# A change to a kernel

A Trainium2 kernel in raw Bass. Each change is traced through the code before it is run; then its result is given, and at the end why.

## The inputs

The reference program's inputs, by name, type and shape:

~~~text
L0_attn_x: float32 [4, 1024, 256]
L0_attn_in_proj_w: float32 [2176, 256]
L0_attn_conv_w: float32 [1024, 1, 4]
L0_attn_conv_b: float32 [1024]
L0_attn_A_param: float32 [16, 64, 64]
L0_attn_ln_w: float32 [1024]
L0_attn_ln_b: float32 [1024]
L0_attn_out_proj_w: float32 [256, 1024]
L0_ffn_router_weight: float32 [16, 256]
L0_ffn_e_bias: float32 [16]
L0_ffn_gate_w: float32 [16, 128, 256]
L0_ffn_up_w: float32 [16, 128, 256]
L0_ffn_down_w: float32 [16, 256, 128]
L0_ffn_sh_gate_w: float32 [256, 256]
L0_ffn_sh_up_w: float32 [256, 256]
L0_ffn_sh_down_w: float32 [256, 256]
~~~

## The kernel

This version passes the check below. Parts that the changes do not touch are left out, as marked.

~~~python
from contextlib import ExitStack
import concourse.bass as bass
from concourse import mybir
P = 128
D = 256
KT = D // P
TOK = 4096
TILE = 512
SUB = TILE // P
NT = TOK // TILE
E = 16
SH = 2
# ... lines 13 to 15 left out
NB = TOK // P
# ... lines 17 to 19 left out
GB = [SUB * n for n in GT]
GMAX = max(GB)
NP = NB // 2
PAIR0 = [2 * t for t in TILE0]
RP = [(4 * n + E) // 4 * 2 for n in GB]
XG_OF = (0, 1, 0)
# ... lines 26 to 31 stand in the diff
PER = 6
WORDS = [(2 * n + PER - 1) // PER for n in RP]
LOGITS = ((0, 0), (1, 0), (0, 2 * P))
ROUND = 8388608.0
# ... lines 36 to 41 left out
HALF = P // 2
# ... lines 43 to 55 left out
def pairs_of_tiles(eng, body):
    for par in range(2):
        body(par, par)
    with eng.Fori(1, NT // 2 - 1) as i:
        for par in range(2):
            body(i * 2 + par, par)
    for par in range(2):
        body(NT - 2 + par, par)
def more(t, ahead):
    return not isinstance(t, int) or t + ahead < NT
def combine_at(g, b):
    return (12 if g == 0 else 4) + 8 * b // 5
def ffn_events():
# ... lines 69 to 78 left out
    for g in range(NG):
        for i in range(RP[g]):
            yield "routed", (g, i)
    for r in (2, 3, 12, 13, 14, 15, 10, 11):
        yield "shared", r
UNITS_OF = {"route": 0, "both": SH, "shared": SH, "routed": 1}
EVENTS = list(ffn_events())
OUTPUTS = [(kind, n) for kind, n in EVENTS if kind != "route"]
def ffn_block(nc, ctx, whole, consts, label, src, dst, scratch, w, shared_sems, nth):
    ident, upper, ones_m = consts["ident"], consts["upper"], consts["ones"]
    def sb(name, shape, dt=F32):
        return ctx.enter_context(nc.sbuf_tensor(f"{label}_{name}", shape, dt))
# ... lines 91 to 103 left out
    wd = sb("wd", [P, NU, D])
    wr = sb("wr", [P, KT, E])
    xn = sb("xn", [P, NB, D])
    xin = sb("xin", [P, NT, SUB, D])
    xq = sb("xq", [P, XQ, SUB, D])
    gbuf = sb("gbuf", [P, GBUF, 4, D])
    yo = sb("yo", [P, YO, TILE])
    xT = sb("xT", [P, 2, TILE])
    sg = sb("sg", [P, 2, 2 * P])
    h = sb("h", [P, 2, 2 * P])
    hT = sb("hT", [P, 4, 2 * P])
    blank = gbuf[:, 0]
# ... lines 116 to 121 stand in the diff
    rstd = sb("rstd", [P, NT, SUB])
    nbias = sb("nbias", [P, NT, SUB])
    score_of = [sb("score0", [P, GMAX * E]), sb("score1", [P, GMAX * E])]
    sc_of = sb("sc", [P, GMAX * E])
# ... lines 126 to 151 left out
    small_in = sem("small_in")
# ... lines 153 to 155 left out
    x_in = sems("x_in", NT)
    q_in = sems("q_in", XQ)
    var_ready = sem("var_ready")
    rstd_ready = sem("rstd_ready")
    nbias_ready = sem("nbias_ready")
    xn_ready = sem("xn_ready")
    xT_in_psum = sem("xT_in_psum")
# ... lines 163 to 185 left out
    stored = sem("stored")
    chain = sem("chain")
    xg = [scratch["xg"][XG_OF[g]] for g in range(NG)]
# ... lines 189 to 193 left out
    at_event = {e: k for k, e in enumerate(EVENTS)}
# ... lines 195 to 198 left out
    EARLY = {(g + 1, i): t for g, i, t in EARLY if i < RP[g + 1]}
    AT_END = [t for t in (4, 1, 6, 5, 7) if t not in EARLY.values()]
    ROUTES = [(k, n) for k, (kind, n) in enumerate(EVENTS) if kind in ("route", "both")]
    COUNT_AT = [("both", 4), ("shared", 0), ("routed", (0, 5))]
    PACK_AT = [("both", 6), ("routed", (0, 1)), ("routed", (0, 9))]
# ... lines 204 to 206 left out
    def routed_before(g):
        return sum(RP[0:g])
    def quad_no(g, q):
        return routed_before(g) // 2 + q
# ... lines 211 to 222 left out
    def routed_units(j):
        return sum(kind == "routed" for kind, _, _, _ in UNITS[0:j])
# ... lines 225 to 231 left out
    def _(sp):
# ... lines 233 to 236 left out
        def fill(g):
            for q in range(RP[g] // 2):
                sp.dma_start(xg_v[g][q], blank).then_inc(filled[g], 16)
        def load_quad(g, q):
# ... lines 241 to 243 left out
            if load >= XQ:
                old = load - XQ
                og = max(i for i in range(NG) if quad_no(i, 0) <= old)
                sp.wait_ge(xT_in_psum, at_event["routed", (og, 2 * (old - quad_no(og, 0)) + 1)] + 1)
            sp.dma_start(xq[:, load % XQ], xg_v[g][q]).then_inc(q_in[load % XQ], 16)
        def store_y(g, i):
            n = routed_before(g) + i
# ... lines 251 to 253 left out
        def store_tile(t):
# ... lines 255 to 257 left out
            sp.dma_start(dst_v[t], xin[:, t]).then_inc(stored, 16)
        sp.dma_start(wr[:], w["router"]).then_inc(small_in, 16)
        sp.dma_start(bias[:], w["e_bias"].partition_broadcast(P)).then_inc(small_in, 16)
        for t in range(NT):
            sp.dma_start(xin[:, t], src_v[t]).then_inc(x_in[t], 16)
# ... lines 263 to 270 left out
        for q in range(XQ):
            load_quad(0, q)
        for g in range(2):
            for i in range(RP[g]):
                store_y(g, i)
                if i % 2 == 0:
                    if XQ + i // 2 < RP[g] // 2:
                        load_quad(g, XQ + i // 2)
                    else:
                        load_quad(g + 1, XQ + i // 2 - RP[g] // 2)
                if (g, i) in EARLY:
                    store_tile(EARLY[g, i])
        for i in range(RP[2]):
            store_y(2, i)
            if i % 2 == 0 and XQ + i // 2 < RP[2] // 2:
                load_quad(2, XQ + i // 2)
# ... lines 287 to 290 left out
        sp.wait_ge(stored, 16 * NT)
    @block.gpsimd
    def _(pool):
        G = nc.gpsimd
        pool.wait_ge(consts["ready"], consts["count"])
        G.memset(half_neg[:], -0.5).then_inc(init_done, 1)
# ... lines 297 to 301 left out
        for g in range(NG):
            G.memset(seg[g][:, :, 0:1], 0.0).then_inc(init_done, 1)
        pool.wait_ge(init_done, 1 + 2 * NG + fresh)
# ... lines 305 to 311 stand in the diff
                                     oob_is_err=False).then_inc(scattered[g], 16)
        def scatter_group(g):
            pool.wait_ge(rows_ready, g + 1)
# ... lines 315 to 321 stand in the diff
                    rstd_of(5 + b)
        def gather_group(g):
            upto = routed_before(g + 1)
            for s in range(YO):
                pool.wait_ge(yo_stored[s], 16 * len(range(s, upto, YO)))
            for b in range(GB[g]):
# ... lines 328 to 333 stand in the diff
                                         bounds_check=2 * RP[g] * P - 1,
                                         oob_is_err=False).then_inc(gathered[n % GBUF], 16)
        for t in range(6):
# ... lines 337 to 344 left out
    def _(act):
        A = nc.scalar
        def normalize(t):
            act.wait_ge(x_in[t], 16)
            act.wait_ge(nbias_ready, t + 1)
            for s in range(SUB):
                A.activation(xn[:, t * SUB + s, :], xin[:, t, s, :], ACT.Identity, bias=nbias[:, t, s:s + 1],
                             scale=rstd[:, t, s:s + 1]).then_inc(xn_ready, 1)
        def take_xT(k):
            act.wait_ge(xT_in_psum, k + 1)
# ... lines 355 to 362 left out
        def silu(j):
            act.wait_ge(gu_ready, j + 1)
            if UNITS[j][0] == "routed":
# ... lines 366 to 369 left out
        def take_y(g, i, yy):
            n = routed_before(g) + i
# ... lines 372 to 379 left out
        for k, (kind, n) in enumerate(EVENTS):
# ... lines 381 to 391 left out
            for u in range(UNITS_OF[kind]):
                silu(j)
                if done_at(j) and done_at(j)[0] == "routed":
# ... lines 395 to 397 left out
    def _(dve):
        V = nc.vector
# ... lines 400 to 407 left out
        def statistics(t):
            new_chain()
            dve.wait_ge(x_in[t], 16)
            for s in range(SUB):
                link(V.bn_stats(bn[:, s, :], xin[:, t, s, :]))
            for s in range(SUB):
                link(V.bn_aggr(mv[:, t, s, :], bn[:, s, :]))
            V.tensor_scalar(var[:, t], mv[:, t, :, 1], LN_EPS, None, ALU.add).then_inc(var_ready, 1)
        def shift_of(t):
            dve.wait_ge(rstd_ready, t + 1)
# ... lines 418 to 425 left out
        def route_group_sums(g):
# ... lines 427 to 430 left out
            link(V.tensor_tensor(by_block(sc_of, g, E), by_block(score_of[g % 2], g, E),
                                 bias[:].unsqueeze(1).broadcast_to([P, GB[g], E]), ALU.add))
# ... lines 433 to 438 left out
            link(V.tensor_tensor(gsum, top1, mid1, ALU.add))
        def route_group_ranks(g):
# ... lines 441 to 443 left out
            link(V.tensor_copy(grank, later[:].unsqueeze(1).broadcast_to([P, GB[g], GROUPS])))
            for d in range(1, GROUPS):
                m = GROUPS - d
                link(V.tensor_tensor(beats[:, :, 0:m], gsum[:, :, 0:m], gsum[:, :, d:], ALU.is_ge))
                link(V.tensor_tensor(grank[:, :, d:], grank[:, :, d:], beats[:, :, 0:m], ALU.add))
# ... lines 449 to 451 left out
            link(V.copy_predicated(seek[:, :, 0:E].rearrange("p s (g c) -> p s g c", c=EPG),
                                   gmask.unsqueeze(3).broadcast_to([P, GB[g], GROUPS, EPG]), by_group(sc_of, g)))
# ... lines 454 to 469 left out
        def place_bases(g):
# ... lines 471 to 475 left out
            link(V.tensor_tensor_scan(run.rearrange("p e s -> p (e s)"), seg[g][:].rearrange("p e s -> p (e s)"),
                                      tot.rearrange("p e s -> p (e s)"), 0.0, ALU.mult, ALU.add))
# ... lines 478 to 485 left out
        def place_rows(g):
            new_chain()
            run = run_of[:, 0:E * GB[g]].rearrange("p (e s) -> p s e", e=E)
            slot, s8, n = by_block(sc_of, g, E), by_block(s8_of, g, 8), 4 * GB[g]
# ... lines 490 to 512 left out
        def route_weights(g):
# ... lines 514 to 520 left out
            V.tensor_tensor(wt, wt, tsum.unsqueeze(2).broadcast_to([P, GB[g], E]), ALU.mult).then_inc(weights_ready, 1)
            dve.wait_ge(weights_ready, g + 1)
        def order_weights(g, ks):
            new_chain()
            same, slot, s8 = by_block(tot_of, g, E), by_block(sc_of, g, E), by_block(s8_of, g, 8)
# ... lines 526 to 540 left out
        def take_part(r, yy):
# ... lines 542 to 545 left out
            V.scalar_tensor_tensor(out=part, in0=y_ps[:, yy % 2], scalar=0.5, in1=part,
                                   op0=ALU.mult, op1=ALU.add).then_inc(part_out, 1)
        def combine(g, b):
# ... lines 549 to 553 left out
            dve.wait_ge(gathered[n % GBUF], 64 * (nth * NB // GBUF + n // GBUF + 1))
# ... lines 555 to 583 left out
        dve.wait_ge(small_in, 32)
# ... lines 585 to 654 left out
    def _(pe):
        T = nc.tensor
        def turn_x(k):
            kind, n = EVENTS[k]
            if kind == "routed":
                load = quad_no(n[0], n[1] // 2)
                pe.wait_ge(q_in[load % XQ], 16 * (load // XQ + 1))
                of = [xq[:, load % XQ, 2 * (n[1] % 2) + s, :] for s in range(2)]
            else:
                pe.wait_ge(xn_ready, SUB * (n // 2 + 1))
                of = [xn[:, 2 * n + s, :] for s in range(2)]
# ... lines 666 to 670 left out
            for s in range(2):
                for d in range(KT):
                    c = (2 * d + s) * P
                    last = T.transpose(xT_ps[:, k % 2, c:c + P], of[s][:, d * P:(d + 1) * P], ident[:])
            last.then_inc(xT_in_psum, 1)
# ... lines 676 to 690 left out
        def weight(of, e):
            if isinstance(e, int):
                return of[:, e, :]
            return of[:, bass.ds(e + SH, 1), :].rearrange("p o c -> p (o c)")
        def gate_up(j, k, experts):
            pe.wait_ge(xT_ready, k + 1)
            if j >= 2 and UNITS[j - 2][0] != "routed":
                pe.wait_ge(hT_done[j % 2], j // 2)
            if UNITS[j][0] == "routed":
# ... lines 700 to 717 left out
        def down(j, yy, experts):
            pe.wait_ge(hT_done[j % 2], j // 2 + 1)
            if UNITS[j][0] != "routed":
                pe.wait_ge(hT_done[(j - 1) % 2], (j - 1) // 2 + 1)
            if yy >= 2:
                if OUTPUTS[yy - 2][0] == "routed":
                    pe.wait_ge(y_out, outputs_before(("routed",), yy - 1))
# ... lines 725 to 727 left out
            units = [j] if kind == "routed" else [j - 1, j]
            for s in range(2):
                for i in units:
                    last = T.matmul(y_ps[:, yy % 2, s * D:(s + 1) * D], hT[:, i % 4, s * P:(s + 1) * P],
                                    weight(wd, experts[i][s]), start=(i == units[0]), stop=(i == units[-1]))
            last.then_inc(y_in_psum, 1)
        def count(g, k):
# ... lines 735 to 737 left out
            T.matmul(xT_ps[:, k % 2, n:2 * n], ones_m[:], m, start=True, stop=True).then_inc(counts_in_psum, 1)
# ... lines 739 to 745 left out
        pe.wait_ge(small_in, 32)
# ... lines 747 to 749 left out
        for k, (kind, n) in enumerate(EVENTS):
# ... lines 751 to 756 left out
            if kind == "routed" and n == (0, 0):
                for piece in range(1, len(PIECES_W)):
                    pe.wait_ge(w_in[piece], 32)
            for u in range(UNITS_OF[kind]):
                if j == 0:
                    pe.wait_ge(w_in[0], 32)
                if kind == "routed":
# ... lines 764 to 772 left out
                if kind == "routed" and (2 * n[1] + 2) % PER == 0 and n[1] + 1 < RP[n[0]]:
# ... lines 774 to 776 left out
                if j >= 1 and UNITS[j - 1][0] == "routed":
# ... lines 778 to 785 left out
def attn_block(nc, ctx, whole, consts, label, src, dst, scratch, w, used):
    ident = consts["ident"]
    def sb(name, shape, dt=F32):
        return ctx.enter_context(nc.sbuf_tensor(f"{label}_{name}", shape, dt))
# ... lines 790 to 794 left out
    xu_ps = psum("xu_ps", [P, 2, TILE])
# ... lines 796 to 800 left out
    wout = sb("wout", [P, CT, 2, D], F32R)
    taps = sb("taps", [P, CT, TAPS])
    vecs = sb("vecs", [P, 3, CT])
    bias_out = sb("bias_out", [P, D])
    rate = sb("rate", [P, 1])
    tab = sb("tab", [P, 4, P])
    chunk_decay = sb("chunk_decay", [P, 1])
    causal = sb("causal", [P, P], I32)
    flag_f = sb("flag_f", [P, 2])
# ... lines 810 to 816 stand in the diff
    rstd = sb("rstd", [P, SUB])
    xT_hi = sb("xT_hi", [P, 2, KT, TILE], F32R)
    xT_lo = sb("xT_lo", [P, 2, KT, TILE], F32R)
    bc = sb("bc", [P, 2, TILE])
# ... lines 821 to 845 left out
    yvar = sb("yvar", [P, 1])
    yrstd = sb("yrstd", [P, 1])
    yneg = sb("yneg", [P, 1])
# ... lines 849 to 862 stand in the diff
        yn_in_psum ynT_hi_ready ynT_lo_ready out_in_psum out_added u_in_psum S_ready S_hi_ready S_lo_ready
        res_in res_biased stored chain pchain flag_sum flag_ready bias_in_psum
        gx_out gbc_out gbc_in gx_in gh_ready pair_done gchain""".split()
    s = {n: sem(n) for n in names}
    def after(eng, name, count):
        if not isinstance(count, int) or count > 0:
            eng.wait_ge(s[name], count)
    def settle(eng):
        eng.wait_ge(s["init_p"], INIT_P)
# ... lines 872 to 878 left out
    wout_raw = stage[:, KT * NCOL:KT * NCOL + CT * D].rearrange("p (c d) -> p c d", c=CT)
# ... lines 880 to 882 left out
    block = ctx.enter_context(nc.Block())
    @block.sync
    def _(sp):
# ... lines 886 to 896 stand in the diff
        sp.dma_start(rate[0:HALF, :], w["A"][0, :].rearrange("(n o) -> n o", o=1)).then_inc(s["rate_in"], 16)
        sp.dma_start(rate[HALF:P, :], w["A"][0, :].rearrange("(n o) -> n o", o=1)).then_inc(s["rate_in"], 16)
        sp.dma_start(win_raw[1], w["in_proj"][:, :, PIECES[1][0]:PIECES[1][1]]).then_inc(s["w_in1"], 16)
        sp.dma_start(taps[:], w["conv_w"]).then_inc(s["small_in"], 16)
        for i, name in enumerate(("conv_b", "ln_w", "ln_b")):
            sp.dma_start(vecs[:, i, :], w[name]).then_inc(s["small_in"], 16)
        sp.dma_start(ga[:], w["A_pairs"]).then_inc(s["ga_in"], 16)
        sp.dma_start(S[:, 0:CT * NST].rearrange("p (j n) -> p j n", n=NST),
                     w["A"].rearrange("(j p) n -> p j n", p=P)).then_inc(s["a_in"], 16)
        sp.dma_start(sz[:, 0:NST], w["A"][0, :].partition_broadcast(P)).then_inc(s["a_in"], 16)
        sp.dma_start(wout_raw, w["out_proj"]).then_inc(s["w_out"], 16)
        for semaphore in used:
# ... lines 909 to 912 left out
        def tile_of(v, t):
            if isinstance(t, int):
                return v[:, t * SUB:(t + 1) * SUB, :]
            return v[:, bass.ds(sp.snap(t * SUB), SUB), :]
        def keep_bc(t, par):
            settle(sp)
            with sp.If(general == 1):
# ... lines 920 to 935 stand in the diff
            for q in range(SUB):
                if isinstance(t, int):
                    chunks, kept, sent = SUB * t + q + 1, 16 * (t + 1), 16 * (SUB * t + q + 1)
# ... lines 939 to 942 left out
                with sp.If(general == 1):
# ... lines 944 to 949 left out
                    with sp.Fori(0, PAIRS) as pair:
                        for c in range(2):
                            if c == 0:
                                sp.wait_ge(s["gx_out"], sent)
                            sp.dma_start(gx[c * HALF:(c + 1) * HALF, :],
                                         xg[bass.ds(pair * 2 + c, 1), :].broadcast_to([HALF, P])).then_inc(s["gx_in"], 16)
                        sp.wait_ge(s["pair_done"], 1)
# ... lines 957 to 968 stand in the diff
    def _(pool):
        links = [0]
        def link(ins):
# ... lines 972 to 977 left out
        G = nc.gpsimd
        made = [0]
        def make(ins):
            made[0] += 1
            ins.then_inc(s["init_p"], 1)
            pool.wait_ge(s["init_p"], made[0])
# ... lines 984 to 995 left out
        make(G.memset(half_neg[:], -0.5))
        make(G.memset(zeros[:], 0.0))
        make(G.memset(upper_twice[:], 0.0))
        make(G.affine_select(out=upper_twice[:].rearrange("p (i n) -> p i n", i=2),
                             in_=upper_twice[:].rearrange("p (i n) -> p i n", i=2), compare_op=ALU.not_equal, fill=1.0,
                             base=-HALF, pattern=[[0, 2], [-1, HALF]], channel_multiplier=1))
# ... lines 1002 to 1004 left out
        make(G.affine_select(out=causal[:], in_=causal[:], compare_op=ALU.is_ge, fill=0, base=0, pattern=[[1, P]],
                             channel_multiplier=-1))
        make(G.affine_select(out=pick[:, 0:1], in_=ones[:, 0:1], compare_op=ALU.is_ge, fill=0.0, base=HALF - 1,
                             pattern=[[0, 1]], channel_multiplier=-1))
        make(G.affine_select(out=pick[:, 1:2], in_=ones[:, 0:1], compare_op=ALU.is_ge, fill=0.0, base=-HALF,
                             pattern=[[0, 1]], channel_multiplier=1))
        def rstd_of(t):
            pool.wait_ge(s["var_ready"], t + 1)
            G.tensor_tensor(rstd[:], var[:], half_neg[:], ALU.pow).then_inc(s["rstd_ready"], 1)
        def scale_bc(t, par, parts=range(4)):
            pool.wait_ge(s["bc_copied"], 2 * (t + 1))
            for i in parts:
                k, n = ((0, P), (1, P), (0, HALF), (1, HALF))[i]
                to = g[0:n, i, :] if i < 3 else c_twice[0:HALF, par, :]
                G.tensor_tensor(to.rearrange("p (q t) -> p q t", q=SUB),
                                bc[0:n, k, :].rearrange("p (q t) -> p q t", q=SUB),
                                tab[0:n, i, :].unsqueeze(1).broadcast_to([n, SUB, P]), ALU.mult).then_inc(s["g_ready"], 1)
# ... lines 1022 to 1027 stand in the diff
            pool.wait_ge(s["raw_ready"], CT * t + j + 1)
            after(pool, "tap0_ready", CT * t + j)
            before = raw[:, j % 2, 0:TAPS - 1]
            end = raw[:, j % 2, TILE:TILE + TAPS - 1]
            if par == 0:
                link(G.tensor_tensor(carry[:, j, :], end, zeros[:], ALU.add))
                link(G.memset(before, 0.0))
            else:
                link(G.tensor_tensor(before, carry[:, j, :], zeros[:], ALU.add))
                link(G.tensor_copy(carry[:, j, :], end))
            if isinstance(t, int) and t == 0 and j % 2:
# ... lines 1039 to 1041 left out
            G.tensor_tensor(xs[:, par, j, :], xs[:, par, j, :], tap0[:], ALU.add).then_inc(s["tap0_ready"], 1)
        pool.wait_ge(s["init_a"], 1)
        G.tensor_scalar(rate[:], rate[:], -1.0, -MAX_RATE, ALU.mult, ALU.max).then_inc(s["rate_ready"], 1)
        rstd_of(0)
        a, b = SPLIT[0]
        pool.wait_ge(s["w_hi"], 2)
        G.tensor_tensor(win_lo[:, :, a:b], win_raw[1][:, :, 0:b - a], win_hi[:, :, a:b].bitcast(F32), ALU.subtract).then_inc(s["w_lo"], 1)
        rstd_of(1)
        pool.wait_ge(s["init_a"], 4)
        pool.wait_ge(s["small_in"], 64)
        pool.wait_ge(s["w_lo_v"], 2)
        for j in range(CT):
            first_tap(0, 0, j)
            if 1 <= j <= 4:
                scale_bc(0, 0, (j - 1,))
        rest_of_m(0, 0)
# ... lines 1058 to 1073 stand in the diff
                    pool.wait_ge(s["S_hi_ready"], c + 1)
                    G.tensor_tensor(S_split[0:HALF], S[0:HALF], S_split[0:HALF].bitcast(F32), ALU.subtract).then_inc(s["S_lo_ready"], 1)
                new_chain()
                settle(pool)
                pool.wait_ge(s["yvar_ready"], c + 1)
                link(G.tensor_tensor(yrstd[:], yvar[:], half_neg[:, 0:1], ALU.pow))
# ... lines 1080 to 1085 stand in the diff
                    first_tap(t + 1, nx, 2 * q + 2)
                if q == SUB - 1 and more(t, 2):
                    first_tap(t + 2, par, 0)
                if q == 1 and more(t, 2):
# ... lines 1090 to 1092 left out
    def _(act):
        A = nc.scalar
        act.wait_ge(s["rate_in"], 32)
        A.activation(rate[:], rate[:], ACT.Exp).then_inc(s["init_a"], 1)
        act.wait_ge(s["rate_ready"], 1)
        act.wait_ge(s["init_p"], INIT_P)
        A.activation(tab[:], expo, ACT.Exp, scale=rate[:, 0:1]).then_inc(s["init_a"], 1)
        act.wait_ge(s["init_a"], 2)
        A.mul(tab[0:HALF, 0, HALF:P], ones[0:HALF, 0:HALF], 0.0).then_inc(s["init_a"], 1)
        A.activation(chunk_decay[:], rate[:], ACT.Exp, scale=float(P)).then_inc(s["init_a"], 1)
        for n, (a, b) in enumerate(PIECES):
            act.wait_ge(s[f"w_in{n}"], 16)
            A.copy(win_hi[:, :, a:b], win_raw[n]).then_inc(s["w_hi"], 1)
        def round_xT(t, par):
            act.wait_ge(s["xT_in_psum"], t + 1)
            A.copy(xT_hi[:, par], mm_ps[:]).then_inc(s["xT_hi_ready"], 1)
        def copy_bc(t, par, i):
            act.wait_ge(s["bc_in_psum"], 2 * t + i + 1)
            after(act, "g_ready", 4 * t)
# ... lines 1112 to 1124 left out
        def copy_xp(t, par, j):
            act.wait_ge(s["xp_in_psum"], CT * t + j + 1)
            after(act, "conv_done", CT * t + j - 1)
# ... lines 1128 to 1133 left out
        def round_ynT(c):
            act.wait_ge(s["yn_in_psum"], c + 1)
            after(act, "out_in_psum", c)
            A.copy(ynT_hi[:].rearrange("p c t -> p (c t)"), zy_ps[:].rearrange("p b t -> p (b t)")).then_inc(s["ynT_hi_ready"], 1)
        def round_X(c):
            act.wait_ge(s["X_in_psum"], c + 1)
            after(act, "y_in_psum", c)
            A.copy(X_hi[:], xu_ps[:].rearrange("p b t -> p (b t)")).then_inc(s["X_hi_ready"], 1)
# ... lines 1142 to 1144 left out
        def silu_z(c):
            act.wait_ge(s["z_in_psum"], c + 1)
            after(act, "y_gated", c)
            A.activation(sz[:], zy_ps[:].rearrange("p b t -> p (b t)"), ACT.Silu).then_inc(s["z_ready"], 1)
        round_xT(0, 0)
        act.wait_ge(s["ga_in"], 16)
        A.activation(ga[:], ga[:], ACT.Exp).then_inc(s["init_a"], 1)
        act.wait_ge(s["init_a"], 5)
        A.activation(ga[:], ga[:], ACT.Exp, scale=-1.0).then_inc(s["init_a"], 1)
        act.wait_ge(s["a_in"], 32)
        A.activation(sz[:, NST:2 * NST], sz[:, 0:NST], ACT.Exp).then_inc(s["init_a"], 1)
        for i in range(2):
            copy_bc(0, 0, i)
        act.wait_ge(s["small_in"], 64)
        act.wait_ge(s["w_lo"], 1)
        act.wait_ge(s["w_lo_v"], 2)
        copy_xp(0, 0, 0)
        copy_xp(0, 0, 1)
        for j in range(2, CT):
            if j == 2:
                act.wait_ge(s["bias_in_psum"], 1)
                A.copy(bias_out[:], y_ps[:, 0, 0:D]).then_inc(s["init_a"], 1)
            silu_x(0, 0, j - 2)
            copy_xp(0, 0, j)
            if j == 3:
                act.wait_ge(s["init_v"], 2)
                A.copy(wout[:, :, 0, :], wout_raw).then_inc(s["w_hi"], 1)
# ... lines 1172 to 1180 left out
        act.wait_ge(s["w_lo_v"], 3)
# ... lines 1182 to 1184 left out
        def tile(t, par):
            nx = 1 - par
            for q in range(SUB):
                c = SUB * t + q
                if not (isinstance(c, int) and c == 0):
                    round_ynT(c - 1)
                if more(t, 1):
                    copy_xp(t + 1, nx, 2 * q + 1)
                if q == 3 and more(t, 2):
# ... lines 1194 to 1198 left out
                if more(t, 1):
                    silu_x(t + 1, nx, 2 * q)
                    if q == 0:
                        with act.If(general == 1):
                            settle(act)
                            act.wait_ge(s["gbc_out"], 16 * (t + 1))
                            copy_bc(t + 1, nx, 0)
                        with act.Else():
                            settle(act)
                            copy_bc(t + 1, nx, 0)
                        copy_bc(t + 1, nx, 1)
                    if q == 1:
                        round_g(t + 1, nx)
                    if q == 2:
                        round_bo(t + 1, nx)
                if q < SUB - 1:
                    normalize_y(c)
                    if more(t, 1):
                        copy_xp(t + 1, nx, 2 * q + 2)
                        round_X(c + 1)
                        silu_z(c + 1)
                        silu_x(t + 1, nx, 2 * q + 1)
                        if q == 2:
                            round_m(t + 1, nx)
# ... lines 1223 to 1225 left out
                else:
                    if more(t, 1):
                        silu_x(t + 1, nx, 2 * q + 1)
                    if more(t, 2):
                        copy_xp(t + 2, par, 0)
                    normalize_y(c)
                    if more(t, 1):
# ... lines 1233 to 1235 left out
        round_ynT(SUB * NT - 1)
    @block.vector
    def _(dve):
        V = nc.vector
# ... lines 1240 to 1247 left out
        def statistics(t):
            new_chain()
            dve.wait_ge(s["x_in"], 16 * (t + 1))
            for i in range(SUB):
                link(V.bn_stats(bn[:, i, :], x_ln[:, i, :]))
            for i in range(SUB):
                link(V.bn_aggr(mv[:, i, :], bn[:, i, :]))
            V.tensor_scalar(var[:], mv[:, :, 1], LN_EPS, None, ALU.add).then_inc(s["var_ready"], 1)
        def normalize(t):
            dve.wait_ge(s["rstd_ready"], t + 1)
            after(dve, "xT_in_psum", t)
# ... lines 1259 to 1266 stand in the diff
        def rest_of_g(t, par):
            dve.wait_ge(s["g_hi_ready"], 4 * (t + 1))
            for i in range(3):
                gh_, gl_, n = ((g1_hi[:, par, :], g1_lo[:, par, :], P), (g23_hi[:, 0, :], g23_lo[:, 0, :], P),
# ... lines 1271 to 1276 left out
        def mask_m(t, par):
            settle(dve)
            dve.wait_ge(s["m_in_psum"], t + 1)
            after(dve, "m_lo_ready", t)
            V.copy_predicated(m_full[:], causal[:].unsqueeze(1).broadcast_to([P, SUB, P]),
                              mm_ps[:, 1, :].rearrange("p (q t) -> p q t", q=SUB)).then_inc(s["m_masked"], 1)
        def convolve(t, par, j, since=1, to=TAPS - 1):
# ... lines 1284 to 1286 left out
            if isinstance(t, int) and t == 0 and j % 2:
                since = 0
            for k in range(since, to):
                ins = V.scalar_tensor_tensor(out=acc, in0=raw[:, j % 2, k:k + TILE], scalar=taps[:, j, k:k + 1], in1=acc,
                                             op0=ALU.mult, op1=ALU.add)
                if k < TAPS - 2:
                    link(ins)
                else:
                    ins.then_inc(s["conv_done"], 1)
        def rest_of_ynT(c):
# ... lines 1297 to 1306 stand in the diff
        dve.wait_ge(s["w_hi"], 1)
        V.tensor_tensor(win_lo[:, :, a:b], win_raw[0], win_hi[:, :, a:b].bitcast(F32), ALU.subtract).then_inc(s["w_lo_v"], 1)
        rest_of_xT(0, 0)
        a, b = SPLIT[1]
        dve.wait_ge(s["w_hi"], 2)
        V.tensor_tensor(win_lo[:, :, a:b], win_raw[1][:, :, a:b], win_hi[:, :, a:b].bitcast(F32), ALU.subtract).then_inc(s["w_lo_v"], 1)
        new_chain()
        dve.wait_ge(s["a_in"], 32)
        link(V.tensor_tensor(S[:, 0:CT * NST].rearrange("p (j n) -> p j n", n=NST),
                             S[:, 0:CT * NST].rearrange("p (j n) -> p j n", n=NST),
                             sz[:, 0:NST].unsqueeze(1).broadcast_to([P, CT, NST]), ALU.not_equal))
        link(V.tensor_reduce(flag_f[:, 0:1], S[:, 0:CT * NST], AX.X, ALU.max))
        dve.wait_ge(s["init_a"], 7)
        link(V.tensor_scalar(sz[:, NST:2 * NST], sz[:, NST:2 * NST], MAX_RATE, None, ALU.is_gt))
        link(V.tensor_reduce(flag_f[:, 1:2], sz[:, NST:2 * NST], AX.X, ALU.max))
        V.tensor_tensor(flag_f[:, 0:1], flag_f[:, 0:1], flag_f[:, 1:2], ALU.add).then_inc(s["init_v"], 1)
# ... lines 1323 to 1326 left out
        for j in range(CT):
            if j == 2:
                dve.wait_ge(s["bias_in_psum"], 1)
                V.tensor_tensor(wout_raw, wout_raw, vecs[:, 1, :].unsqueeze(2).broadcast_to([P, CT, D]),
                                ALU.mult).then_inc(s["init_v"], 1)
            if j == 5:
                dve.wait_ge(s["w_hi"], 3)
                V.tensor_tensor(wout[:, :, 1, :], wout_raw, wout[:, :, 0, :].bitcast(F32), ALU.subtract).then_inc(s["w_lo_v"], 1)
# ... lines 1335 to 1342 left out
        def rest_of_X(c):
            dve.wait_ge(s["X_hi_ready"], c + 1)
            V.tensor_tensor(X_lo[:], xu_ps[:].rearrange("p b t -> p (b t)"), X_hi[:].bitcast(F32),
                            ALU.subtract).then_inc(s["X_lo_ready"], 1)
        rest_of_X(0)
        def statistics_y(c):
# ... lines 1349 to 1354 left out
            V.tensor_scalar(yvar[:], ymv[:, 1:2], LN_EPS, None, ALU.add).then_inc(s["yvar_ready"], 1)
        def tile(t, par):
            nx = 1 - par
            for q in range(SUB):
                c = SUB * t + q
                start = isinstance(c, int) and c == 0
# ... lines 1361 to 1363 left out
                with dve.If(general == 1):
# ... lines 1365 to 1372 left out
                    with dve.Fori(0, PAIRS) as pair:
# ... lines 1374 to 1378 left out
                        V.tensor_tensor_scan(gh, ga[:, bass.ds(pair, 1)].broadcast_to([P, P]), gx,
                                             gs[:, bass.ds(pair, 1)], ALU.mult, ALU.add).then_inc(s["gchain"], 1)
# ... lines 1381 to 1387 left out
                with dve.Else():
                    dve.wait_ge(s["u_in_psum"], c + 1)
                    after(dve, "S_lo_ready", c)
                    u = xu_ps[:].rearrange("p b t -> p (b t)")
                    if first:
                        V.tensor_copy(S[:], u).then_inc(s["S_ready"], 1)
                    else:
                        V.scalar_tensor_tensor(out=S[:], in0=S[:], scalar=chunk_decay[:, 0:1], in1=u,
                                               op0=ALU.mult, op1=ALU.add).then_inc(s["S_ready"], 1)
                if more(t, 1):
                    convolve(t + 1, nx, 2 * q)
                dve.wait_ge(s["y_in_psum"], c + 1)
                dve.wait_ge(s["z_ready"], c + 1)
                after(dve, "yn_in_psum", c)
                V.tensor_tensor(yn[:], y_ps[:].rearrange("p b t -> p (b t)"), sz[:], ALU.mult).then_inc(s["y_gated"], 1)
                if q < SUB - 1:
                    if q == 2 and more(t, 1):
                        rest_of_bo(t + 1, nx)
                    statistics_y(c)
# ... lines 1407 to 1419 stand in the diff
                        rest_of_g(t + 1, nx)
                    if q == 2 and more(t, 2):
                        normalize(t + 2)
                    rest_of_X(c + 1)
                else:
# ... lines 1425 to 1437 stand in the diff
            nc.tensor.matmul(out, w_hi, x_hi, start=start, stop=False)
            nc.tensor.matmul(out, w_hi, x_lo, start=False, stop=False)
            return nc.tensor.matmul(out, w_lo, x_hi, start=False, stop=stop)
        def transpose_xn(t):
            pe.wait_ge(s["xn_ready"], SUB * (t + 1))
            after(pe, "raw_ready", CT * t)
            for k in range(KT):
                for i in range(SUB):
                    last = nc.tensor.transpose(mm_ps[:, k, i * P:(i + 1) * P], xn[:, i, k * P:(k + 1) * P], ident[:])
            last.then_inc(s["xT_in_psum"], 1)
# ... lines 1448 to 1452 left out
        def project_bc(t, par):
            for i, col in enumerate((COL_BC, COL_CB)):
                if isinstance(t, int) and t == 0:
# ... lines 1456 to 1462 left out
        def decays(t, par):
            pe.wait_ge(s["raw_ready"], CT * t + (CT if isinstance(t, int) and t == 0 else 6))
# ... lines 1465 to 1478 left out
        def transpose_yn(c):
            pe.wait_ge(s["z_ready"], min(c + 2, SUB * NT) if isinstance(c, int) else c + 2)
# ... lines 1481 to 1484 left out
        def project_out(c):
            pe.wait_ge(s["ynT_lo_ready"], c + 1)
            pe.wait_ge(s["S_ready"], min(c + 2, SUB * NT) if isinstance(c, int) else c + 2)
            for j in range(CT):
                for i in range(2):
                    nc.tensor.matmul(xu_ps[:, 0, 0:D], ynT_hi[:, j, :], wout[:, j, i, :], start=(j == 0 and i == 0), stop=False)
                last = nc.tensor.matmul(xu_ps[:, 0, 0:D], ynT_lo[:, j, :], wout[:, j, 0, :], start=False,
                                        stop=(j == CT - 1))
            last.then_inc(s["out_in_psum"], 1)
        def project_z(c, par, q, n):
            if n == 0:
                after(pe, "ynT_lo_ready", c - 1)
# ... lines 1497 to 1503 left out
        def transpose_x(t, c, par, q):
            if q == 0:
                pe.wait_ge(s["xs_ready"], CT * (t + 1))
            if isinstance(c, int) and c < 2:
                after(pe, "S_ready", c)
            for j in tuple(range(SUB, CT)) + tuple(range(SUB)):
                if j == 0 and not (isinstance(c, int) and c < 2):
                    pe.wait_ge(s["out_added"], c - 1)
                last = nc.tensor.transpose(xu_ps[:, j // SUB, (j % SUB) * P:(j % SUB + 1) * P],
# ... lines 1513 to 1516 left out
        pe.wait_ge(s["w_lo_v"], 1)
        project_bc(0, 0)
        pe.wait_ge(s["w_lo_v"], 2)
        pe.wait_ge(s["w_lo"], 1)
        project_x(0, 0, 0, "bc_copied", 1)
        project_x(0, 0, 1, "bc_copied", 2)
        pe.wait_ge(s["init_v"], 1)
        pe.wait_ge(s["init_p"], INIT_P)
        nc.tensor.matmul(zy_ps[:, 0, 0:1], consts["ones"][:], flag_f[:, 0:1], start=True, stop=True).then_inc(s["flag_sum"], 1)
        pe.wait_ge(s["w_out"], 16)
        pe.wait_ge(s["small_in"], 64)
        for j in range(CT):
            last = nc.tensor.matmul(y_ps[:, 0, 0:D], vecs[:, 2, j:j + 1].broadcast_to([P, P]), wout_raw[:, j, :],
# ... lines 1530 to 1543 left out
        pe.wait_ge(s["init_a"], 8)
        pe.wait_ge(s["w_lo_v"], 3)
        general = pe.value_load(flag[0:1, 0:1], min_val=0, max_val=1)
        def tile(t, par):
            nx = 1 - par
            for q in range(SUB):
                c = SUB * t + q
                start = isinstance(c, int) and c == 0
# ... lines 1552 to 1555 left out
                with pe.If(general == 1):
                    nc.tensor.matmul(xu_ps[:, 0, 0:2], ident[:], pick[:], start=True, stop=True).then_inc(s["u_in_psum"], 1)
                with pe.Else():
                    if q == 0:
                        pe.wait_ge(s["bo_lo_ready"], t + 1)
                    for n in range(2):
                        cols = slice(n * TILE, (n + 1) * TILE)
                        last = product(xu_ps[:, n, :], bo_hi[:, par, q, :], bo_lo[:, par, q, :], X_hi[:, cols], X_lo[:, cols],
                                       True, True)
                    last.then_inc(s["u_in_psum"], 1)
                after(pe, "y_gated", c)
# ... lines 1567 to 1707 left out
~~~

## The check

Each version is built for the chip and then run in the instruction-level simulator with its race detector on. The run must end, and the outputs must be finite and agree with the reference within bounds. A version can fail by a data race, a semaphore race, a deadlock, NaN or inf, wrong values, a read of memory that it has not written, or a refusal by the build. The simulator fills memory that was never written with NaN and refuses most reads of bytes that still belong to an earlier tile.

## Change 1, to the kernel above

~~~diff
--- before.py
+++ after.py
@@ -26,6 +26,8 @@
 XQ = 4
 YO = 4
 GBUF = 4
+REST_SCATTER = (0, 2, 1)
+REST_GATHER = (0, 0, 0)
 PIECES_W = [(0, SH), (SH, SH + 6), (SH + 6, SH + 11), (SH + 11, NU)]
 NORMALIZE_AT = {("both", 4): 3, ("both", 6): 4, ("both", 7): 5, ("shared", 8): 6, ("shared", 9): 7}
 LATE = (2, 3, 10, 11)
@@ -116,6 +118,7 @@
     bias = sb("bias", [P, E])
     later = sb("later", [P, GROUPS])
     half_neg = sb("half_neg", [P, SUB])
+    idle = sb("idle", [P, 2 * NB])
     bn = sb("bn", [P, SUB, 6])
     mv = sb("mv", [P, NT, SUB, 2])
     var = sb("var", [P, NT, SUB])
@@ -305,7 +308,13 @@
         def rstd_of(t):
             pool.wait_ge(var_ready, t + 1)
             G.tensor_tensor(rstd[:, t], var[:, t], half_neg[:], ALU.pow).then_inc(rstd_ready, 1)
+        rests = [0]
+        def rest():
+            G.tensor_tensor(idle[:, rests[0]:rests[0] + 1], ones_m[:, 0:1], half_neg[:, 0:1], ALU.pow)
+            rests[0] += 1
         def scatter(g, b):
+            if REST_SCATTER[g] and b and b % REST_SCATTER[g] == 0:
+                rest()
             for k in range(4):
                 G.indirect_dma_start(xg[g], bass.IndirectOffsetOnAxis(ap=rows[g][:, b, k:k + 1], axis=0),
                                      xn[:, SUB * TILE0[g] + b, :], None, bounds_check=2 * RP[g] * P - 1,
@@ -315,7 +324,8 @@
             if fresh and g < 2:
                 pool.wait_ge(filled[g], 16 * (RP[g] // 2))
             if XG_OF[g] != g:
-                pool.wait_ge(xT_in_psum, at_event["routed", (XG_OF[g], RP[XG_OF[g]] - 1)] + 1)
+                for slot in range(XQ):
+                    pool.wait_ge(q_in[slot], 16 * len(range(slot, routed_before(XG_OF[g] + 1) // 2, XQ)))
             for b in range(GB[g]):
                 scatter(g, b)
                 if g == 0 and b in (1, 2):
@@ -328,6 +338,8 @@
                 n = SUB * TILE0[g] + b
                 if n >= GBUF:
                     pool.wait_ge(combined, n - GBUF + 1)
+                if REST_GATHER[g] and b and b % REST_GATHER[g] == 0:
+                    rest()
                 for k in range(4):
                     G.indirect_dma_start(gbuf[:, n % GBUF, k, :], None, yg[g],
                                          bass.IndirectOffsetOnAxis(ap=rows[g][:, b, k:k + 1], axis=0),
@@ -810,7 +822,7 @@
     flag = sb("flag", [P, 1], I32)
     half_neg = sb("half_neg", [P, SUB])
     x_ln = sb("x_ln", [P, SUB, D])
-    xn = sb("xn", [P, SUB, D])
+    xn = x_ln
     bn = sb("bn", [P, SUB, 6])
     mv = sb("mv", [P, SUB, 2])
     var = sb("var", [P, SUB])
@@ -849,14 +861,14 @@
     ynb = sb("ynb", [P, 1])
     ynT_hi = sb("ynT_hi", [P, CT, P], F32R)
     ynT_lo = sb("ynT_lo", [P, CT, P], F32R)
-    x_res = sb("x_res", [P, SUB, D])
+    x_res = sb("x_res", [P, 2, SUB, D])
     ga = sb("ga", [P, PAIRS])
     gx, gb, gc, gh = (S[:, i * P:(i + 1) * P] for i in range(4))
     gbc = S[:, 4 * P:6 * P].rearrange("p (k t) -> p k t", k=2)
     gs = S_split[:, 0:PAIRS].bitcast(F32)
     pick = sb("pick", [P, 2])
     upper_twice = sb("upper_twice", [P, P])
-    names = """rate_ready w_in0 w_in1 small_in rate_in a_in ga_in w_out w_hi w_lo w_lo_v init_p init_v init_a x_in ln_read var_ready rstd_ready
+    names = """rate_ready w_in0 w_in1 small_in rate_in a_in ga_in w_out w_hi w_lo w_lo_v init_p init_v init_a x_in var_ready rstd_ready
         xn_ready xT_in_psum xT_hi_ready xT_lo_ready bc_in_psum bc_copied g_ready g_hi_ready g_lo_ready bo_in_psum
         bo_hi_ready bo_lo_ready m_in_psum m_masked m_hi_ready m_lo_ready xp_in_psum raw_ready tap0_ready conv_done
         xs_ready X_in_psum X_hi_ready X_lo_ready z_in_psum z_ready y_in_psum y_gated yvar_ready ynb_ready yn_ready
@@ -886,11 +898,11 @@
         def load_x(t):
             if isinstance(t, int):
                 if t:
-                    sp.wait_ge(s["ln_read"], t)
+                    sp.wait_ge(s["xT_in_psum"], t)
                 sp.dma_start(x_ln[:], src_v[:, t * SUB:(t + 1) * SUB, :]).then_inc(s["x_in"], 16)
             else:
                 at = sp.snap(t * SUB)
-                sp.wait_ge(s["ln_read"], t)
+                sp.wait_ge(s["xT_in_psum"], t)
                 sp.dma_start(x_ln[:], src_v[:, bass.ds(at, SUB), :]).then_inc(s["x_in"], 16)
         load_x(0)
         sp.dma_start(win_raw[0], w["in_proj"][:, :, PIECES[0][0]:PIECES[0][1]]).then_inc(s["w_in0"], 16)
@@ -920,16 +932,19 @@
                 sp.wait_ge(s["bc_copied"], 2 * (t + 1))
                 sp.dma_start(bcg[par], bc[:]).then_inc(s["gbc_out"], 16)
         keep_bc(0, 0)
-        def store(t):
+        def store(t, par):
             settle(sp)
             to = tile_of(dst_v, t)
             sp.wait_ge(s["out_added"], SUB * (t + 1))
-            sp.dma_start(to, x_res[:]).then_inc(s["stored"], 16)
-        def load_res(t):
+            sp.dma_start(to, x_res[:, par]).then_inc(s["stored"], 16)
+        def load_res(t, par):
             settle(sp)
             of = tile_of(src_v, t)
-            after(sp, "stored", 16 * t)
-            sp.dma_start(x_res[:], of).then_inc(s["res_in"], 16)
+            if isinstance(t, int):
+                after(sp, "res_biased", t)
+            after(sp, "stored", 16 * (t - 1))
+            sp.dma_start(x_res[:, par], of).then_inc(s["res_in"], 16)
+        load_res(0, 0)
         def tile(t, par):
             if more(t, 2):
                 load_x(t + 2)
@@ -957,12 +972,13 @@
                         sp.sem_clear(s["pair_done"])
                 if q == 0:
                     if not (isinstance(t, int) and t == 0):
-                        store(t - 1)
-                    load_res(t)
+                        store(t - 1, 1 - par)
+                    if more(t, 1):
+                        load_res(t + 1, 1 - par)
                 if q == 1 and more(t, 1):
                     keep_bc(t + 1, 1 - par)
         pairs_of_tiles(sp, tile)
-        store(NT - 1)
+        store(NT - 1, 1)
         sp.wait_ge(s["stored"], 16 * NT)
         sp.wait_ge(s["x_in"], 16 * NT)
     @block.gpsimd
@@ -1022,6 +1038,10 @@
         def rest_of_m(t, par):
             pool.wait_ge(s["m_hi_ready"], t + 1)
             G.tensor_tensor(m_lo[:, par], m_full[:], m_hi[:, par].bitcast(F32), ALU.subtract).then_inc(s["m_lo_ready"], 1)
+        def add_bias(t, par):
+            pool.wait_ge(s["res_in"], 16 * (t + 1))
+            G.tensor_tensor(x_res[:, par], x_res[:, par], bias_out[:].unsqueeze(1).broadcast_to([P, SUB, D]),
+                            ALU.add).then_inc(s["res_biased"], 1)
         def first_tap(t, par, j):
             new_chain()
             settle(pool)
@@ -1058,16 +1078,13 @@
         pool.wait_ge(s["w_lo_v"], 3)
         pool.wait_ge(s["init_a"], 8)
         first_tap(1, 1, 0)
+        add_bias(0, 0)
         pool.wait_ge(s["flag_ready"], 1)
         general = pool.value_load(flag[0:1, 0:1], min_val=0, max_val=1)
         def tile(t, par):
             nx = 1 - par
             for q in range(SUB):
                 c = SUB * t + q
-                if q == 1:
-                    pool.wait_ge(s["res_in"], 16 * (t + 1))
-                    G.tensor_tensor(x_res[:], x_res[:], bias_out[:].unsqueeze(1).broadcast_to([P, SUB, D]),
-                                    ALU.add).then_inc(s["res_biased"], 1)
                 if more(t, 1):
                     first_tap(t + 1, nx, 2 * q + 1)
                 with pool.If(general == 0):
@@ -1080,6 +1097,8 @@
                 G.tensor_tensor(ynb[:], yneg[:], yrstd[:], ALU.mult).then_inc(s["ynb_ready"], 1)
                 if q == 0 and more(t, 1):
                     scale_bc(t + 1, nx)
+                if q == 2 and more(t, 1):
+                    add_bias(t + 1, nx)
                 if q == 3 and more(t, 1):
                     rest_of_m(t + 1, nx)
                 if q < SUB - 1 and more(t, 1):
@@ -1259,8 +1278,6 @@
             for i in range(SUB):
                 V.tensor_scalar(xn[:, i, :], x_ln[:, i, :], mv[:, i, 0:1], rstd[:, i:i + 1],
                                 ALU.subtract, ALU.mult).then_inc(s["xn_ready"], 1)
-            dve.wait_ge(s["xn_ready"], SUB * (t + 1))
-            V.memset(bn[:, 0, 0:1], 0.0).then_inc(s["ln_read"], 1)
         def rest_of_xT(t, par):
             dve.wait_ge(s["xT_hi_ready"], t + 1)
             V.tensor_tensor(xT_lo[:, par], mm_ps[:], xT_hi[:, par].bitcast(F32), ALU.subtract).then_inc(s["xT_lo_ready"], 1)
@@ -1297,10 +1314,10 @@
             dve.wait_ge(s["ynT_hi_ready"], c + 1)
             V.tensor_tensor(ynT_lo[:].rearrange("p c t -> p (c t)"), zy_ps[:].rearrange("p b t -> p (b t)"),
                             ynT_hi[:].rearrange("p c t -> p (c t)").bitcast(F32), ALU.subtract).then_inc(s["ynT_lo_ready"], 1)
-        def add_out(t, c, q):
+        def add_out(t, par, c, q):
             dve.wait_ge(s["out_in_psum"], c + 1)
             dve.wait_ge(s["res_biased"], t + 1)
-            V.tensor_tensor(x_res[:, q, :], xu_ps[:, 0, 0:D], x_res[:, q, :], ALU.add).then_inc(s["out_added"], 1)
+            V.tensor_tensor(x_res[:, par, q, :], xu_ps[:, 0, 0:D], x_res[:, par, q, :], ALU.add).then_inc(s["out_added"], 1)
         statistics(0)
         normalize(0)
         a, b = PIECES[0]
@@ -1407,13 +1424,13 @@
                     if q == 2 and more(t, 1):
                         mask_m(t + 1, nx)
                     if q == 1:
-                        add_out(t, c - 1, q - 1)
+                        add_out(t, par, c - 1, q - 1)
                     if more(t, 1):
                         convolve(t + 1, nx, 2 * q + 1)
                     if q == 0 and not start:
-                        add_out(t - 1, c - 1, SUB - 1)
+                        add_out(t - 1, nx, c - 1, SUB - 1)
                     if q == 2:
-                        add_out(t, c - 1, q - 1)
+                        add_out(t, par, c - 1, q - 1)
                     if q == 0 and more(t, 2):
                         statistics(t + 2)
                     if q == 1 and more(t, 1):
@@ -1425,13 +1442,13 @@
                     if more(t, 2):
                         rest_of_xT(t + 2, par)
                     statistics_y(c)
-                    add_out(t, c - 1, q - 1)
+                    add_out(t, par, c - 1, q - 1)
                     if more(t, 1):
                         convolve(t + 1, nx, 2 * q + 1)
                         rest_of_X(c + 1)
         pairs_of_tiles(dve, tile)
         rest_of_ynT(SUB * NT - 1)
-        add_out(NT - 1, SUB * NT - 1, SUB - 1)
+        add_out(NT - 1, 1, SUB * NT - 1, SUB - 1)
     @block.tensor
     def _(pe):
         def product(out, w_hi, w_lo, x_hi, x_lo, start, stop):
~~~

### Trace

1. The hunks in order.
   - Constants REST_SCATTER (0,2,1) and REST_GATHER (0,0,0).
   - New SBUF tile `idle` [P, 64], with `rest()` writing one column of it from `scatter` and, nominally, from the gather.
   - The scatter wait for a shared xg moves from `xT_in_psum` to the four `q_in` semaphores.
   - Attention: `xn` becomes `x_ln`, and `x_res` gains a parity dimension.
   - `ln_read` disappears, with its DVE wait and memset, and `load_x` waits on `xT_in_psum`.
   - `store` and `load_res` take a parity. `load_res` runs one tile ahead, and the first is issued before the loop.
   - The Pool bias add becomes `add_bias`: tile 0 before the loop, tile t+1 at q == 2.
   - `add_out` takes a parity.

2. Space. FFN grows by 64*4 = 256 bytes per partition; the total cannot be formed. In attention, `xn` gave up 4*256*4 = 4096 bytes and `x_res` takes 4096 more, so the net is zero.

3. `rest()`. Does it read unwritten bytes or leave `idle`? `ones_m` is a constant, and Pool waits `consts["ready"]` first. `half_neg` is memset by Pool and covered by `pool.wait_ge(init_done, 1 + 2 * NG + fresh)`. The op is a [P,1] SBUF pow, the same kind as `rstd_of`. Calls: g=1 at b=2,4,..., g=2 at b=1,2,.... The GB sum is at most 32, under 64 columns. Every call writes its own column and nothing reads `idle`, so no two accesses conflict inside the block. No semaphore marks its completion. The bytes could only meet a later block's tensor after the Block ends; those lines are not printed and stay a small residue.

4. Scatter of group 2 into xg[0]. Are all reads of group 0 finished? The wait for each slot is `16 * len(range(slot, routed_before(1) // 2, XQ))`. `routed_before(1)` is RP[0], which is even, so the loads are quads 0 to RP[0]/2-1, and `load % XQ` picks the same slots. With, say, 18 quads, slots 0 and 1 want 80, and slots 2 and 3 want 64.

5. Could a later load's early increments fill that count? The Trainium skill's DMA page warns of two DMAs in flight sharing a semaphore. Load n+4 on a slot is issued only after `sp.wait_ge(xT_in_psum, ...)` for load n. PE gave that only after `pe.wait_ge(q_in[load % XQ], 16 * (load // XQ + 1))`. So only one load per slot is in flight, and the count is exact.

6. The old wait was stronger. Does anything lean on the rest of it? The scatter reads `xn` of group 2; `rows_ready` g+1 comes from routing those same tokens. Their scores needed `turn_x`, which waits on `xn_ready` (the routing lines are partly left out). Earlier scatters into xg[0] precede the quad loads. The new wait is met earlier than the old one, so it adds no cycle.

7. `xn = x_ln`, in place. `V.tensor_scalar(xn[:, i, :], x_ln[:, i, :], ...)` reads and writes identical addresses, with no partial overlap. The shift and scale come from `mv` and `rstd`, not from the overwritten tile. The statistics finished earlier, since `rstd_ready` follows `var_ready`.

8. Who overwrites `x_ln`? `load_x(t)` waits for `xT_in_psum` >= t, meaning tile t-1 is transposed. That increment rides on the last transpose, and matmuls complete in order. The transposes waited for `xn_ready` SUB*t, so all normalizing writes and reads are done. It also follows that `x_in` of the previous tile had arrived, so only one `x_in` load is in flight.

9. The removed DVE wait and memset. `mv` and `bn` are next written by a later `statistics` on the same FIFO engine, behind an `x_in` wait that now implies the transpose. `rstd` is rewritten by Pool only after the next `var_ready`, issued after `normalize` on DVE. Nothing loses its order.

10. Does the longer `load_x` wait close a cycle? `load_x(1)` stands in lines left out, not in the shown DMA run. Tile 0's transpose needs `rstd_of(0)`, hence `rate_in`, whose DMAs are among those shown. `load_x(2)` at tile 0 wants `xT_in_psum` 2. Pool's `first_tap(1, 1, 0)` before the loop needs `raw_ready` 9, so tile 1 is projected, hence transposed, before the loop. Middle, t=3: `load_x(5)` wants 5, that is tile 4 transposed. DVE does `rest_of_xT(4)` in tile 2 at q=3, so PE's transpose lies there and needs no later SP command. Last load: `load_x(7)` at t=5 wants 7, tile 6, transposed in tile 4.

11. `load_res` and first trips. `load_res(0, 0)` has no count to wait for. Pool's `add_bias(0, 0)` waits `res_in` 16 and follows `init_a` 8; counting ACT's increments, the eighth is `bias_out`. Tile 0, q=0: `load_res(1, 1)` waits `res_biased` 1, and 16*0 is skipped. Tile 1: `store(0, 0)`, then `load_res(2, 0)` waits `res_biased` 2 and `stored` 16. The buffer is free.

12. In the dynamic loop the `res_biased` wait is absent. Could `load_res(t+1)` fly beside `load_res(t)` on `res_in`? Take t=3: `stored` 48 follows `store(2)`, which waited for `out_added` 12. Its last add needs chunk 11's output, which needs `ynb_ready` of chunk 11. Pool gives that in tile 2 at q=3, after `add_bias(3)` at q=2 had passed its wait `res_in` >= 64. So `load_res(3)` has landed before `load_res(4)` starts. Ordered.

13. Cycle through `add_bias(t+1)`? At t=3, q=2 Pool waits `res_in` 80, from `load_res(4, 0)`. SP needs `add_out(2)` of q=3, run by DVE at tile 3, q=0. That needs PE's `project_out(11)`, with `S_ready` 13, chunk 12 on DVE at the start of that same q=0. Pool has already issued the taps for q=0 and q=1 and the `ynb` of q=2. No loop.

14. Parities. Tile t uses par; `add_out(t - 1, nx, ...)` and `store(t - 1, 1 - par)` agree. The end uses `add_out(NT - 1, 1, ...)` and `store(NT - 1, 1)` with NT-1 = 7, odd. `add_out` waits `res_biased` t+1, so the bias add is complete. `store(6)` and `store(7)` may fly together, but only the full total 128 is awaited, and they touch different halves.

15. Weighing. The riskiest new access is the residual prefetch without `res_biased` in the loop; `store`'s `out_added` wait, through Pool's `ynb_ready` order, closes it. The aliased `x_ln` is closed by `sp.wait_ge(s["xT_in_psum"], t)`. What remains is the unprinted position of `load_x(1)` and the unsignalled `idle` writes at the block's end. The forecast is that the version passes.

Verdict before the run: it passes the check (chance of passing: 88 in 100).

### Result

The version passed the check.

## Why change 1 passed

A near version failed with a semaphore race:

~~~text
SemaphoreRace: Pool (I-11275) waits for semaphore $217 at_res_in >= 16, which can be met by SP (I-10117) (incremented it to 16) and also by SP (I-10155) (incremented it to 32): on hardware the wait may pass after either.
~~~

From that version to this one:

~~~diff
--- before.py
+++ after.py
@@ -941,4 +941,6 @@
             settle(sp)
             of = tile_of(src_v, t)
+            if isinstance(t, int):
+                after(sp, "res_biased", t)
             after(sp, "stored", 16 * (t - 1))
             sp.dma_start(x_res[:, par], of).then_inc(s["res_in"], 16)
~~~

The easiest place to break is the residual prefetch. `load_res(0, 0)` runs before the loop and `load_res(t + 1, 1 - par)` at tile 0 issues tile 1's load. Both add 16 to `res_in`, and `after(sp, "stored", 16 * (t - 1))` is skipped there because the count is 0. The two halves of `x_res` differ, so the danger is the count, not the bytes.

`after(sp, "res_biased", t)` makes SP wait for 1 before the second load. Pool raises `res_biased` only after `pool.wait_ge(s["res_in"], 16 * (t + 1))` has passed at 16, so one load is in flight. Without it, Pool's wait `at_res_in >= 16` could be met by I-10117 or I-10155, likely these two loads.

The rule comes from the message. The DMA page agrees: two DMAs in flight on one semaphore can fill a count before the first has landed.

In the dynamic tiles the line is absent, yet order holds. `load_res(4)` waits for `stored` 48, so for `out_added` 12. That needs chunk 11's `ynb_ready`, which Pool gives after `add_bias(3)` passed its wait for 64.

The trace in hindsight. The forecast was right. Step 12 decided it for the dynamic tiles, tracing `stored` 48 back to the wait for 64. For tile 0, step 11 quotes the needed wait, "`load_res(1, 1)` waits `res_biased` 1", but concludes only that the buffer is free. It never says that this wait keeps `res_in` unambiguous, which is exactly what the near version lost. Steps 6 and 10 leaned on left-out lines (part of the routing, and the place of `load_x(1)`), and step 3 left the unsignalled `idle` writes open. The pass settles these for the simulator; on the chip they are not run.

To carry over. When a load is moved a tile ahead on a shared DMA semaphore, check in the first trips, where a `stored` count falls to 0 and is skipped, that the consumer's wait on the earlier load has passed, or that load's full count has arrived, before the next load is issued, even if the buffers differ.
